# A change to a kernel

A Trainium2 kernel in raw Bass. Each change is traced through the code before it is run; then its result is given, and at the end why.

## The inputs

From the reference program:

~~~python
kernel_name = 'mk_adj_resnorm_d4_adj_r2_64a9f6'
~~~

The reference program's inputs, by name, type and shape:

~~~text
x: float32 [64, 128, 128]
adj: int32 [64, 128, 128]
nodemask: float32 [64, 128]
L0_gnn_W_fwd: float32 [128, 128]
L0_gnn_W_bwd: float32 [128, 128]
L0_gnn_W_loop: float32 [128, 128]
L0_gnn_Wg_fwd: float32 [128, 128]
L0_gnn_Wg_bwd: float32 [128, 128]
L0_gnn_Wg_loop: float32 [128, 128]
L0_gnn_b_fwd: float32 [39, 128]
L0_gnn_b_bwd: float32 [39, 128]
L0_gnn_b_loop: float32 [1, 128]
L0_gnn_bg_fwd: float32 [39, 128]
L0_gnn_bg_bwd: float32 [39, 128]
L0_gnn_bg_loop: float32 [1, 128]
L1_gnn_W: float32 [128, 128]
L1_gnn_a_1: float32 [128, 1]
L1_gnn_a_2: float32 [128, 1]
L1_gnn_a_12: float32 [128, 128]
L1_gnn_W_1: float32 [128, 128]
L1_gnn_W_2: float32 [128, 128]
L2_gnn_Wq: float32 [128, 128]
L2_gnn_bq: float32 [128]
L2_gnn_Wk: float32 [128, 128]
L2_gnn_bk: float32 [128]
L2_gnn_Wv: float32 [128, 128]
L2_gnn_bv: float32 [128]
L2_gnn_Wo: float32 [128, 128]
L2_gnn_bo: float32 [128]
L3_gnn_W: float32 [128, 128]
L3_gnn_a: float32 [32]
~~~

## The kernel

This version passes the check below. Parts that the changes do not touch are left out, as marked.

~~~python
from contextlib import ExitStack
import concourse.bass as bass
from concourse import mybir
F32 = mybir.dt.float32
BF16 = mybir.dt.bfloat16
I32 = mybir.dt.int32
ALU = mybir.AluOpType
ACT = mybir.ActivationFunctionType
AX = mybir.AxisListType
GRAPHS, N, D = 64, 128, 128
G = 4
BATCHES = GRAPHS // G
W = G * D
HEADS = 8
# ... lines 15 to 20 left out
MASKED = -1e30
REL_LAST = 40
RELS = REL_LAST - 1
def need(eng, sem, value):
    if not isinstance(value, int) or value > 0:
        eng.wait_ge(sem, value)
def need_or(eng, sem, value, before, count):
    if isinstance(value, int) and value <= 0:
        eng.wait_ge(before, count)
    else:
        eng.wait_ge(sem, value)
def real(b):
    return not isinstance(b, int) or 0 <= b < BATCHES
def every_batch(eng, body, before=False, after=0):
    for b in range(-1 if before else 0, 4):
        body(b, b % 2, b // 2)
    with eng.Fori(2, BATCHES // 2 - 1) as turn:
        body(2 * turn, 0, turn)
        body(2 * turn + 1, 1, turn)
    for b in range(BATCHES - 2, BATCHES + after):
        body(b, b % 2, b // 2)
def build(nc, t, out, layers=4):
    ctx = ExitStack()
    with ctx:
        def sb(name, shape, dt=F32):
            return ctx.enter_context(nc.sbuf_tensor(name, shape, dt))
        sems = {}
        def sem(name):
            if name not in sems:
                sems[name] = ctx.enter_context(nc.semaphore(name))
            return sems[name]
        bank = [ctx.enter_context(nc.psum_tensor(f"bank{i}", [128, 512], F32)) for i in range(8)]
        def cols(i, n=D):
            return slice(i * n, i * n + n)
        identf = sb("identf", [128, 128])
# ... lines 56 to 59 left out
        neghalf = sb("neghalf", [128, G])
        NAT = ["L0_gnn_W_loop", "L0_gnn_Wg_loop", "L1_gnn_W", "L1_gnn_a_12", "L2_gnn_Wq", "L2_gnn_Wk",
               "L2_gnn_Wv", "L2_gnn_Wo", "L3_gnn_W", "L0_gnn_W_fwd", "L0_gnn_Wg_fwd", "L0_gnn_W_bwd",
               "L0_gnn_Wg_bwd"]
        nat_all = sb("nat_all", [128, len(NAT) * 128])
# ... lines 65 to 70 stand in the diff
        bo_row = sb("bo_row", [128, D])
        a3_row = sb("a3_row", [128, 2 * HD])
        w12 = sb("w12", [128, 2 * D])
        w1T = sb("w1T", [128, 128])
        a12T = sb("a12T", [128, 128])
# ... lines 76 to 79 left out
        gT = {k: sb(f"gT_{k}", [128, 128]) for k in ("loop", "fwd", "bwd")}
# ... lines 81 to 87 left out
        wh_w = sb("wh_w", [128, D + 2 * HEADS])
        X = sb("X", [128, GRAPHS * D])
        mask1 = sb("mask1", [128, GRAPHS * N], BF16)
        mask2 = sb("mask2", [128, GRAPHS * N], BF16)
        top = sb("top", [128, BATCHES])
        topmost = sb("topmost", [128, 1])
# ... lines 94 to 100 stand in the diff
        bn = [sb(f"bn{s}", [128, G * 6]) for s in range(2)]
        mv = [sb(f"mv{s}", [128, G * 2]) for s in range(2)]
        ln = [sb(f"ln{s}", [128, 3 * G]) for s in range(2)]
        loopm = [sb(f"loopm{s}", [128, W]) for s in range(2)]
        hg = [sb(f"hg{s}", [128, 2 * W]) for s in range(2)]
        vals = [sb(f"vals{s}", [128, W]) for s in range(2)]
        uT = [hg[s][:, 0:W] for s in range(2)]
        y2 = [hg[s][:, W:2 * W] for s in range(2)]
        lk = [sb(f"lk{s}", [128, W]) for s in range(2)]
        e1 = [loopm[s] for s in range(2)]
        small_t = [vals[s] for s in range(2)]
        pT1 = [sb(f"pT1{s}", [128, W]) for s in range(2)]
        elu = [sb(f"elu{s}", [128, W]) for s in range(2)]
        nm1 = [sb(f"nm1{s}", [128, G]) for s in range(2)]
        den1 = [sb(f"den1{s}", [128, G]) for s in range(2)]
        rd1 = [sb(f"rd1{s}", [128, G]) for s in range(2)]
# ... lines 117 to 122 stand in the diff
        t3 = [sb(f"t3{i}", [128, HQ * N]) for i in range(2)]
        nmx = [sb(f"nmx{i}", [128, HQ]) for i in range(4)]
        den = [sb(f"den{i}", [128, HQ]) for i in range(4)]
        rd = [sb(f"rd{i}", [128, HQ]) for i in range(4)]
        rd3 = [sb(f"rd3{i}", [128, HEADS]) for i in range(2)]
        oT = [sb(f"oT{i}", [128, 2 * N]) for i in range(2)]
        eT = [sb(f"eT{s}", [128, W], BF16) for s in range(2)]
        er = sb("er", [128, G * 2 * HEADS])
        ep = sb("ep", [128, G * 128], BF16)
        block = ctx.enter_context(nc.Block())
        def v3(ap, a):
            return ap.rearrange("p (a c) -> p a c", a=a)
        def over(ap, shape):
# ... lines 136 to 141 stand in the diff
        def add(dst, lhsT, rhs=None, after=-1):
            prep.append((dst, lhsT, rhs, after))
            return len(prep) - 1
        for k in ("loop", "fwd", "bwd"):
# ... lines 146 to 151 stand in the diff
        p = add(a12T[:], nat["L1_gnn_a_12"])
        p = add(a12w[:], a12T[:], w1T[:], p)
        add(bil[:], w1T[:], a12w[:], p)
        add(qT_w[:], nat["L2_gnn_Wq"])
        add(kT_w[:], nat["L2_gnn_Wk"])
# ... lines 157 to 163 stand in the diff
        gbias = lk[0][:, 0:4 * D]
        gsum = kexp[:, 0:GRAPHS * D]
        rel = sb("rel", [128, 1])
        gmv, gbn, gln = mv[0][:, 0:2], bn[0][:, 0:6], ln[0][:, 0:3]
        STEPS = GRAPHS * (RELS + 1)
        def if_general(eng, body):
            eng.wait_ge(sem("flag_set"), 1)
            value = eng.value_load(flag[0:1, 0:1], min_val=0, max_val=1)
            with eng.If(value > 0):
                eng.wait_ge(sem("L0_norm_done"), BATCHES)
                body(eng)
                eng.wait_ge(sem("G_kept"), 16 * GRAPHS)
        def general_steps(eng, step, bias=None):
# ... lines 177 to 179 left out
            with eng.Fori(0, RELS) as r:
                if bias:
                    bias(r)
                with eng.Fori(0, GRAPHS) as g:
                    step(GRAPHS * (r + 1) + g, g, False, r)
        def general_sync(sp):
            def body(sp):
                def bias(r):
                    sp.wait_ge(sem("G_hg"), GRAPHS * (r + 1))
                    for i, n in enumerate(("b_fwd", "bg_fwd", "b_bwd", "bg_bwd")):
                        src = t[f"L0_gnn_{n}"][bass.ds(r, 1), :].rearrange("a d -> (a d)").partition_broadcast(128)
                        sp.dma_start(gbias[:, cols(i)], src).then_inc(sem("G_bias"), 16)
                def load(i, g, loop, r):
                    need(sp, sem("G_sum"), i)
                    sp.dma_start(gx, t["x"][bass.ds(g, 1)].rearrange("g n d -> (g n) d")).then_inc(sem("G_x"), 16)
                    sp.dma_start(ga, t["adj"][bass.ds(g, 1)].rearrange("g n d -> (g n) d")).then_inc(sem("G_adj"), 16)
                general_steps(sp, load, bias)
                def again(g):
                    sp.wait_ge(sem("G_sum"), STEPS)
                    need(sp, sem("G_y"), g)
                    sp.dma_start(gx, t["x"][bass.ds(g, 1)].rearrange("g n d -> (g n) d")).then_inc(sem("G_x"), 16)
                    sp.wait_ge(sem("G_norm"), g + 1)
                    sp.dma_start(X[:, bass.ts(g, D)], xn[0][:, 0:D]).then_inc(sem("G_kept"), 16)
                for s in range(2):
                    sp.wait_ge(sem(f"L0_kept{s}"), 16 * BATCHES // 2)
                again(0)
                with sp.Fori(1, GRAPHS) as g:
# ... lines 207 to 218 stand in the diff
                dve.wait_ge(sem("G_rel"), 2)
                def bias(r):
                    dve.wait_ge(sem("G_onehot"), GRAPHS * (r + 1))
                    dve.wait_ge(sem("G_bias"), 64 * (r + 1))
                    nc.vector.tensor_scalar(rel[:], rel[:], 1.0, None, ALU.add).then_inc(sem("G_rel"), 1)
                def step(i, g, loop, r):
                    dve.wait_ge(sem("G_adj"), 16 * (i + 1))
                    nc.vector.tensor_copy(gaf, ga).then_inc(sem("G_adjf"), 1)
                    dve.wait_ge(sem("G_T_mm"), i + 1)
                    nc.vector.tensor_copy(gxT, bank[0][:, 0:128]).then_inc(sem("G_xT"), 1)
                    if not loop:
                        dve.wait_ge(sem("G_rel"), r + 3)
                        nc.vector.tensor_scalar(onehot[:, 0:N], bank[1][:, 0:N], rel[:], None, ALU.is_equal)
                    nc.vector.tensor_scalar(onehot[:, N:2 * N], gaf, rel[:], None, ALU.is_equal).then_inc(sem("G_onehot"), 1)
                    dve.wait_ge(sem("G_hg_mm"), i + 1)
                    if loop:
                        nc.vector.tensor_tensor(ghg[:, 0:2 * D], bank[2][:, 0:2 * D], hg_bias[:], ALU.add).then_inc(sem("G_hg"), 1)
                    else:
                        nc.vector.tensor_tensor(ghg, bank[2][:], gbias, ALU.add).then_inc(sem("G_hg"), 1)
                    dve.wait_ge(sem("G_gate"), i + 1)
                    n = 1 if loop else 2
                    h = v3(ghg, 4)
                    nc.vector.tensor_tensor(v3(gvals, 2)[:, 0:n, :], h[:, 0:2 * n:2, :], h[:, 1:2 * n:2, :], ALU.mult)\
                      .then_inc(sem("G_vals"), 1)
                    dve.wait_ge(sem("G_z_mm"), i + 1)
                    total = gsum[:, bass.ts(g, D)]
                    if loop:
                        nc.vector.tensor_copy(total, bank[3][:, 0:D]).then_inc(sem("G_sum"), 1)
                    else:
                        nc.vector.tensor_tensor(total, bank[3][:, 0:D], total, ALU.add).then_inc(sem("G_sum"), 1)
                general_steps(dve, step, bias)
                def norm(g):
# ... lines 251 to 261 left out
                    nc.vector.tensor_scalar(gln[:, 1:2], gmv[:, 1:2], EPS, None, ALU.add).then_inc(sem("G_stats"), 1)
# ... lines 263 to 266 left out
        def general_act(act):
            def body(act):
                def step(i, g, loop, r):
                    act.wait_ge(sem("G_hg"), i + 1)
                    gate = v3(ghg, 4)[:, 1:(2 if loop else 4):2, :]
                    nc.scalar.activation(gate, gate, ACT.Sigmoid).then_inc(sem("G_gate"), 1)
                general_steps(act, step)
            if_general(act, body)
        def general_pe(pe):
            pe.wait_ge(sem("top_set"), 1)
            nc.tensor.transpose(bank[7][0:1, 0:128], topmost[:], identf[:]).then_inc(sem("top_mm"), 1)
            def body(pe):
                def step(i, g, loop, r):
                    mm = nc.tensor.matmul
                    pe.wait_ge(sem("G_x"), 16 * (i + 1))
                    pe.wait_ge(sem("G_adjf"), i + 1)
                    nc.tensor.transpose(bank[0][:, 0:128], gx, identf[:])
                    nc.tensor.transpose(bank[1][:, 0:128], gaf, identf[:]).then_inc(sem("G_T_mm"), 1)
                    pe.wait_ge(sem("G_onehot"), i + 1)
                    if loop:
                        mm(bank[2][:, 0:2 * D], gxT, hg_w["loop"][:], start=True, stop=True).then_inc(sem("G_hg_mm"), 1)
                    else:
                        mm(bank[2][:, 0:2 * D], gxT, hg_w["fwd"][:], start=True, stop=True)
                        mm(bank[2][:, 2 * D:4 * D], gxT, hg_w["bwd"][:], start=True, stop=True).then_inc(sem("G_hg_mm"), 1)
                    pe.wait_ge(sem("G_vals"), i + 1)
                    if loop:
                        mm(bank[3][:, 0:D], onehot[:, N:2 * N], gvals[:, 0:D], start=True, stop=True).then_inc(sem("G_z_mm"), 1)
                    else:
                        mm(bank[3][:, 0:D], onehot[:, 0:N], gvals[:, 0:D], start=True, stop=False)
                        mm(bank[3][:, 0:D], onehot[:, N:2 * N], gvals[:, D:2 * D], start=False, stop=True).then_inc(sem("G_z_mm"), 1)
                general_steps(pe, step)
            if_general(pe, body)
        def general_pool(pool):
            def body(pool):
                def norm(g):
# ... lines 302 to 305 left out
                    nc.gpsimd.tensor_scalar(xn[0][:, 0:D], yb[0][:, 0:D], gln[:, 0:1], gln[:, 2:3], ALU.add, ALU.mult)\
                      .then_inc(sem("G_norm"), 1)
                norm(0)
                with pool.Fori(1, GRAPHS) as g:
                    norm(g)
            if_general(pool, body)
# ... lines 312 to 323 stand in the diff
                    sp.dma_start(x_of(b), xn[s][:]).then_inc(sem(f"L{L}_kept{s}"), 16)
                else:
                    sp.dma_start(out[bass.ts(b, G)].rearrange("g n d -> n g d"), v3(xn[s][:], G))\
                      .then_inc(sem(f"L{L}_kept{s}"), 16)
            def layer(L, load, lag):
                def both(b, s, turn):
                    if real(b):
                        load(b, s, turn)
                    if real(b - lag):
                        keep(L, b - lag, (s + lag) % 2, turn)
                every_batch(sp, both)
                for b in range(BATCHES, BATCHES + lag):
                    both(b, b % 2, b // 2)
# ... lines 337 to 343 stand in the diff
                        sp.wait_ge(sem(f"L{L}_xT_mm"), free)
# ... lines 345 to 351 stand in the diff
                    layer(L, stage(L), lag)
            for s in range(2):
                sp.wait_ge(sem(f"L{layers - 1}_kept{s}"), 16 * BATCHES // 2)
        def norm_pow(pool, L, b, s, turn):
            if isinstance(b, int) and b < 2:
                if L > 0:
                    pool.wait_ge(sem(f"L{L - 1}_kept{s}"), 16 * BATCHES // 2)
# ... lines 359 to 363 left out
        def norm_scale(L, s, graphs):
            for g in graphs:
                last = nc.gpsimd.tensor_scalar(xn[s][:, cols(g)], yb[s][:, cols(g)], ln[s][:, g:g + 1],
                                               ln[s][:, 2 * G + g:2 * G + g + 1], ALU.add, ALU.mult)
            if g == G - 1:
                last.then_inc(sem(f"L{L}_norm_done"), 1)
        def norm_pool(pool, L, b, s, turn):
            norm_pow(pool, L, b, s, turn)
            norm_scale(L, s, range(G))
        def y_slot_free(dve, L, b):
            if isinstance(b, int) and b < 2:
                if L > 0:
                    dve.wait_ge(sem(f"L{L - 1}_norm_done"), BATCHES - 1 + b)
            else:
                dve.wait_ge(sem(f"L{L}_norm_done"), b - 1)
        def stats_nodes(dve, L, b, s, graphs):
            dve.wait_ge(sem(f"L{L}_y_done"), b + 1)
            for g in graphs:
                nc.vector.bn_stats(bn[s][:, cols(g, 6)], yb[s][:, cols(g)])
        def stats_done(dve, L, s):
            dve.drain()
            for g in range(G):
                nc.vector.bn_aggr(mv[s][:, cols(g, 2)], bn[s][:, cols(g, 6)])
            dve.drain()
            m = v3(mv[s][:], G)
            nc.vector.tensor_scalar(ln[s][:, 0:G], m[:, :, 0], -1.0, None, ALU.mult)
            nc.vector.tensor_scalar(ln[s][:, G:2 * G], m[:, :, 1], EPS, None, ALU.add)\
              .then_inc(sem(f"L{L}_stats_done"), 1)
        def stats_dve(dve, L, b, s):
            stats_nodes(dve, L, b, s, range(G))
            stats_done(dve, L, s)
# ... lines 395 to 400 stand in the diff
            nc.gpsimd.memset(neghalf[:], -0.5).then_inc(sem("pool_set"), 1)
            steps = 1
            pool.wait_ge(sem("pool_set"), steps)
            def select(out_, pattern, base, op=ALU.not_equal, fill=1.0, step=1):
                nonlocal steps
                nc.gpsimd.affine_select(out=out_, in_=out_, compare_op=op, fill=fill, base=base,
                                        pattern=pattern, channel_multiplier=step).then_inc(sem("pool_set"), 1)
                steps += 1
                pool.wait_ge(sem("pool_set"), steps)
            select(identf[:], [[-1, 128]], 0)
            nc.gpsimd.tensor_copy(identb[:], identf[:]).then_inc(sem("ident"), 1)
            select(headmask[:], [[-HD, HEADS]], 0, ALU.is_ge, 0.0)
            select(headmask[:], [[HD, HEADS]], HD - 1, ALU.is_ge, 0.0, -1)
            for part in range(3):
# ... lines 415 to 430 stand in the diff
            if layers > 2:
                def layer2(b, s, turn):
                    if real(b + 1):
                        pool.wait_ge(sem("L2_k"), b + 2)
                        need(pool, sem("L2_s_mm"), UNITS * b)
                        nc.gpsimd.tensor_tensor(kexp[:, cols((1 - s) * HEADS, W)], kT[:],
                                                headmask[:, 0:1].broadcast_to([128, W]), ALU.mult)
                        for h in range(1, HEADS):
                            last = nc.gpsimd.tensor_scalar(kexp[:, cols((1 - s) * HEADS + h, W)], kT[:],
                                                           headmask[:, h:h + 1], 1.0, ALU.mult, ALU.mult)
                        last.then_inc(sem("L2_kexp"), 1)
                    if real(b - 1):
                        norm_pool(pool, 2, b - 1, 1 - s, turn - 1 + s)
                every_batch(pool, layer2, before=True, after=1)
            if layers > 3:
                def layer3(b, s, turn):
                    for u in range(UNITS):
                        if real(b):
                            pool.wait_ge(sem("L3_max"), UNITS * b + u + 1)
                            nc.gpsimd.tensor_tensor(v3(P[u % 4][:], HQ), v3(P[u % 4][:], HQ),
                                                    nmx[u % 4][:].unsqueeze(2).broadcast_to([128, HQ, N]), ALU.add)\
# ... lines 452 to 457 left out
                every_batch(pool, layer3, after=2)
        @block.scalar
        def _(act):
            def row(ap, n):
# ... lines 462 to 470 stand in the diff
                      (a3_row[:], row(t["L3_gnn_a"], 2 * HD))]
# ... lines 472 to 487 stand in the diff
                    act.wait_ge(sem("L1_max"), b)
                    need(act, sem("L1_pT_mm"), b - 2)
                    for g in range(G):
                        last = nc.scalar.activation(e1[1 - s][:, cols(g)], lk[1 - s][:, cols(g)], ACT.Exp,
                                                    bias=nm1[1 - s][:, g:g + 1], accum_out=den1[1 - s][:, g:g + 1])
                    last.then_inc(sem("L1_exp"), 1)
                if real(b - 2):
                    act.wait_ge(sem("L1_z_mm"), b - 1)
                    need(act, sem("L1_y_done"), b - 3)
                    nc.scalar.activation(elu[s][:], bank[5][:], ACT.Relu, scale=-1.0).then_inc(sem("L1_neg"), 1)
                    act.wait_ge(sem("L1_neg"), b - 1)
                    nc.scalar.activation(elu[s][:], elu[s][:], ACT.Exp, scale=-1.0).then_inc(sem("L1_elu_exp"), 1)
                if real(b):
                    act.wait_ge(sem("L1_u_mm"), b + 1)
                    nc.scalar.activation(uT[s], bank[1][:], ACT.Identity, bias=wa1[:, 0:1]).then_inc(sem("L1_uT"), 1)
                    act.wait_ge(sem("L1_y2_mm"), b + 1)
                    nc.scalar.copy(y2[s], bank[3][:]).then_inc(sem("L1_y2"), 1)
                if real(b - 1):
                    act.wait_ge(sem("L1_pT_mm"), b)
                    need(act, sem("L1_z_mm"), b - 2)
                    nc.scalar.copy(pT1[1 - s][:], bank[4][:]).then_inc(sem("L1_pT"), 1)
# ... lines 509 to 512 left out
            if layers > 1:
                every_batch(act, layer1, after=2)
            def copy_pT(L, b, u, lag):
                bb, uu = b + (u - lag) // UNITS, (u - lag) % UNITS
                if real(bb):
                    act.wait_ge(sem(f"L{L}_pT_mm"), UNITS * bb + uu + 1)
                    need(act, sem(f"L{L}_pv_mm"), UNITS * bb + uu - 1)
                    nc.scalar.copy(pT[uu % 2][:], bank[2 + uu % 2][:]).then_inc(sem(f"L{L}_pT"), 1)
            def copy_oT(L, b, u, lag):
                if (u - lag) % 2 == 0:
                    bb, g = b + (u - lag) // UNITS, (u - lag) % UNITS // 2
                    if real(bb):
                        act.wait_ge(sem(f"L{L}_pv_mm"), UNITS * bb + 2 * g + 2)
                        need(act, sem(f"L{L}_out_mm"), G * bb + g - 1)
                        nc.scalar.copy(oT[g % 2][:], bank[6][:, cols(g % 2, 2 * N)]).then_inc(sem(f"L{L}_oT"), 1)
            def layer2(b, s, turn):
                for u in range(UNITS):
# ... lines 530 to 535 left out
                    if real(b):
# ... lines 537 to 539 left out
                        for j in range(HQ):
                            last = nc.scalar.activation(P[u % 4][:, cols(j)], bank[u % 2][:, cols(j)], ACT.Exp,
                                                        bias=nmx[u % 4][:, j:j + 1], accum_out=den[u % 4][:, j:j + 1])
# ... lines 543 to 546 left out
            def layer3(b, s, turn):
                for u in range(UNITS):
# ... lines 549 to 559 left out
                    if real(b + 1):
                        if u == 1:
                            act.wait_ge(sem("L3_xT_mm"), b + 2)
                            need(act, sem("L3_wh_mm"), b + 1)
                            nc.scalar.copy(xT[1 - s][:], bank[4][:]).then_inc(sem("L3_xT"), 1)
                        if u == 5:
                            act.wait_ge(sem("L3_split"), 6 * (b + 1) + 1)
                            need(act, sem("L3_pv_mm"), UNITS * b)
                            for i in range(2):
                                last = nc.scalar.copy(
                                    vx[1 - s][:, cols(i, 2 * HEADS * HP)].rearrange("p (g h c) -> p g h c", g=2, h=HEADS)[:, :, :, 0:HD],
                                    v3(bank[4 + i][:], 2)[:, :, 0:D].rearrange("p g (h c) -> p g h c", h=HEADS))
                            last.then_inc(sem("L3_wh"), 1)
                        if u == 7:
                            act.wait_ge(sem("L3_eT_mm"), b + 2)
                            need(act, sem("L3_s_mm"), UNITS * b)
                            nc.scalar.copy(eT[1 - s][:], bank[5][:].bitcast(BF16)[:, 0:W]).then_inc(sem("L3_eT"), 1)
            if layers > 3:
                every_batch(act, layer3, before=True, after=1)
        @block.vector
# ... lines 580 to 589 stand in the diff
            for half in range(2):
# ... lines 591 to 631 stand in the diff
                    dve.wait_ge(sem("L1_xT_mm"), b + 1)
                    need(dve, sem("L1_z_mm"), b - 1)
                    nc.vector.tensor_copy(xT[s][:], bank[0][:]).then_inc(sem("L1_xT"), 1)
                if real(b - 1):
                    dve.wait_ge(sem("L1_exp"), b)
                    nc.vector.reciprocal(rd1[1 - s][:], den1[1 - s][:]).then_inc(sem("L1_rden"), 1)
                    dve.wait_ge(sem("L1_rden"), b)
                    nc.vector.tensor_tensor(v3(e1[1 - s][:], G), v3(e1[1 - s][:], G),
                                            rd1[1 - s][:].unsqueeze(2).broadcast_to([128, G, N]),
                                            ALU.mult).then_inc(sem("L1_p"), 1)
                if real(b - 2):
                    dve.wait_ge(sem("L1_elu_exp"), b - 1)
                    nc.vector.scalar_tensor_tensor(elu[s][:], bank[5][:], 0.0, elu[s][:], ALU.max, ALU.add)\
                      .then_inc(sem("L1_elu"), 1)
                    y_slot_free(dve, 1, b - 2)
                    dve.wait_ge(sem("L1_elu"), b - 1)
                    nc.vector.scalar_tensor_tensor(yb[s][:], elu[s][:], -1.0, x_of(b - 2), ALU.add, ALU.add)\
                      .then_inc(sem("L1_y_done"), 1)
                    stats_dve(dve, 1, b - 2, s)
                if real(b):
# ... lines 652 to 655 left out
                    nc.vector.tensor_reduce(nm1[s][:], v3(lk[s][:], G), AX.X, ALU.max, negate=True).then_inc(sem("L1_max"), 1)
            if layers > 1:
                every_batch(dve, layer1, after=2)
            def layer2(b, s, turn):
                for u in range(UNITS):
# ... lines 661 to 666 left out
                    if u == 2 and real(b + 1):
                        dve.wait_ge(sem("L2_xT_mm"), b + 2)
                        need(dve, sem("L2_v_mm"), b)
                        nc.vector.tensor_copy(xT[1 - s][:], bank[4][:]).then_inc(sem("L2_xT"), 1)
                    if u == 4 and real(b + 1):
                        dve.wait_ge(sem("L2_k_mm"), b + 2)
                        need(dve, sem("L2_kexp"), b + 1)
                        nc.vector.tensor_scalar(kT[:], bank[5][:], qk_bias[:, 1:2], None, ALU.add).then_inc(sem("L2_k"), 1)
                    if u == 0 and real(b):
                        dve.wait_ge(sem("L2_v_mm"), b + 1)
                        need(dve, sem("L2_pv_mm"), UNITS * (b - 1))
                        nc.vector.tensor_tensor(
# ... lines 679 to 681 left out
                            ALU.add).then_inc(sem("L2_v"), 1)
# ... lines 683 to 704 left out
            def split_e(dve, b, n):
                def part(k):
                    return v3(ep[:], G)[:, :, 32 * k:32 * k + 2 * HEADS]
                rest = v3(er[:], G)
# ... lines 709 to 721 left out
            def layer3(b, s, turn):
                for u in range(UNITS):
# ... lines 724 to 738 left out
                    if u % 2 == 0:
                        bb, g = b + (u - 8) // UNITS, u // 2
                        if real(bb):
                            o = bank[7][:, cols(g % 2, 2 * N)].rearrange("p (h c) -> p h c", h=HEADS)
                            dve.wait_ge(sem("L3_out_mm"), G * bb + g + 1)
                            if g == 0:
                                y_slot_free(dve, 3, bb)
                            nc.vector.reciprocal(rd3[g % 2][:], o[:, :, HD]).then_inc(sem("L3_rden"), 1)
                            dve.wait_ge(sem("L3_rden"), G * bb + g + 1)
                            nc.vector.tensor_tensor(v3(yb[1 - s][:, cols(g)], HEADS), o[:, :, 0:HD],
                                                    rd3[g % 2][:].unsqueeze(2).broadcast_to([128, HEADS, HD]), ALU.mult)\
                              .then_inc(sem("L3_out"), 1)
                    if u == 7 and real(b - 1):
                        dve.wait_ge(sem("L3_out"), G * b)
                        nc.vector.tensor_tensor(yb[1 - s][:], yb[1 - s][:], x_of(b - 1), ALU.add)\
# ... lines 754 to 759 left out
                        if u == 5:
                            stats_done(dve, 3, s)
            if layers > 3:
                every_batch(dve, layer3, before=True, after=2)
        @block.tensor
# ... lines 765 to 808 stand in the diff
                    pe.wait_ge(sem("L1_pT"), b - 1)
                    need(pe, sem("L1_elu"), b - 2)
                    for g in range(G):
                        mm(bank[5][:, cols(g)], xT[s][:, cols(g)], w12[:, 0:D], start=True, stop=False)
                        last = mm(bank[5][:, cols(g)], pT1[s][:, cols(g)], y2[s][:, cols(g)], start=False, stop=True)
                    last.then_inc(sem("L1_z_mm"), 1)
                if real(b):
                    pe.wait_ge(sem(f"L1_staged{s}"), 16 * (turn + 1))
                    need(pe, sem("L1_xT"), b)
                    transposes(bank[0], xs[s], G).then_inc(sem("L1_xT_mm"), 1)
                    pe.wait_ge(sem("L1_xT"), b + 1)
                    need(pe, sem("L1_uT"), b)
                    mm(bank[1][:], bil[:], xT[s][:], start=True, stop=True).then_inc(sem("L1_u_mm"), 1)
                    need_or(pe, sem("L1_y2"), b, sem("L0_y_done"), BATCHES)
                    for g in range(G):
                        last = mm(bank[3][:, cols(g)], xT[s][:, cols(g)], w12[:, D:2 * D], start=True, stop=True)
# ... lines 825 to 829 left out
                if real(b):
                    need(pe, sem("L1_leaky"), b)
                    mm(bank[2][:], identb[:], mask1[:, bass.ts(b, W)], start=True, stop=False)
                    for g in range(G):
                        mm(bank[2][:, cols(g)], xT[s][:, cols(g)], wa2[:], start=False, stop=False)
# ... lines 835 to 862 left out
            def layer2(b, s, turn):
                for u in range(UNITS):
                    if real(b):
# ... lines 866 to 873 left out
                        mm(bank[u % 2][:], qT[s][:, cols(g)], kh, start=False, stop=True).then_inc(sem("L2_s_mm"), 1)
                    if real(b + 1):
                        if u == 1:
                            pe.wait_ge(sem(f"L2_staged{1 - s}"), 16 * (turn + 1 if s == 0 else turn + 2))
                            need(pe, sem("L2_q"), b + 1)
                            transposes(bank[4], xs[1 - s], G).then_inc(sem("L2_xT_mm"), 1)
                        if u == 3:
                            pe.wait_ge(sem("L2_xT"), b + 2)
                            need_or(pe, sem("L2_v"), b + 1, sem("L1_elu"), BATCHES)
                            mm(bank[5][:], kT_w[:], xT[1 - s][:], start=True, stop=True).then_inc(sem("L2_k_mm"), 1)
                        if u == 5:
                            mm(bank[4][:], qT_w[:], xT[1 - s][:], start=True, stop=True).then_inc(sem("L2_q_mm"), 1)
# ... lines 886 to 904 left out
            def layer3(b, s, turn):
                for u in range(UNITS):
# ... lines 907 to 919 left out
                    if real(b + 1):
                        if u == 0:
                            pe.wait_ge(sem(f"L3_staged{1 - s}"), 16 * (turn + 1 if s == 0 else turn + 2))
                            need(pe, sem("L3_wh"), b + 1)
                            transposes(bank[4], xs[1 - s], G).then_inc(sem("L3_xT_mm"), 1)
# ... lines 925 to 938 left out
                    if u % 2 == 1:
                        bb, g = b + (u - 7) // UNITS, (u - 7) % UNITS // 2
                        if real(bb):
                            pe.wait_ge(sem("L3_oT"), G * bb + g + 1)
                            need_or(pe, sem("L3_out"), G * bb + g, sem("L2_out"), BATCHES)
                            transposes(bank[7][:, cols(g % 2, 2 * N)], oT[g % 2], 2).then_inc(sem("L3_out_mm"), 1)
# ... lines 945 to 960 left out
~~~

## The check

Each version is built for the chip and then run in the instruction-level simulator with its race detector on. The run must end, and the outputs must be finite and agree with the reference within bounds. A version can fail by a data race, a semaphore race, a deadlock, NaN or inf, wrong values, a read of memory that it has not written, or a refusal by the build. The simulator fills memory that was never written with NaN and refuses most reads of bytes that still belong to an earlier tile. The race detector takes semaphore waits and drains, with what follows from them, as order. Queue order serves between TensorE's matmuls and transposes, except in the row-tile case below; on another engine it does not order a compute instruction's write after an earlier compute instruction's read, whatever the distance. It also counts as data races, when nothing orders them, two engines on one PSUM bank and 32-partition quadrant, reads included; two matmuls from different row tiles of one tiling mode into one bank and quadrant; and two Pool instructions in which different Q7 cores both read or both write the same 16 partitions, the cores being counted from each operand's start partition. A wait on an engine's compute instruction covers its earlier compute instructions. Most reads of SBUF or PSUM bytes last written under another tensor's name are refused, padding included.

## Change 1, to the kernel above

~~~diff
--- before.py
+++ after.py
@@ -65,6 +65,11 @@
         nat = {n: nat_all[:, cols(i)] for i, n in enumerate(NAT)}
         hg_w = {k: sb(f"hg_w_{k}", [128, 2 * D]) for k in ("loop", "fwd", "bwd")}
         hg_bias = sb("hg_bias", [128, 2 * D])
+        bias_rest = sb("bias_rest", [128, 2 * D])
+        bias_part = sb("bias_part", [128, 2 * D], BF16)
+        bias3 = sb("bias3", [128, 4 * D], BF16)
+        ones = sb("ones", [128, 128], BF16)
+        minus_one = sb("minus_one", [128, 1])
         a_cols = sb("a_cols", [128, 2])
         qk_bias = sb("qk_bias", [128, 3])
         bv_row = sb("bv_row", [128, D])
@@ -94,7 +99,6 @@
         toprow = sb("toprow", [1, 1])
         flag = sb("flag", [1, 1], I32)
         xs = [sb(f"xs{s}", [128, W]) for s in range(2)]
-        adj = [sb(f"adj{s}", [128, W], I32) for s in range(2)]
         xT = [sb(f"xT{s}", [128, W]) for s in range(2)]
         xn = [sb(f"xn{s}", [128, W]) for s in range(2)]
         yb = [sb(f"yb{s}", [128, W]) for s in range(2)]
@@ -117,6 +121,7 @@
         qT = [uT[s] for s in range(2)]
         kT = sb("kT", [128, W])
         kexp = sb("kexp", [128, 2 * HEADS * W])
+        adj = kexp[:].bitcast(I32)
         vx = [sb(f"vx{s}", [128, G * HEADS * HP]) for s in range(2)]
         P = [sb(f"P{i}", [128, HQ * N]) for i in range(4)]
         pT = [sb(f"pT{i}", [128, HQ * N]) for i in range(2)]
@@ -136,6 +141,8 @@
             return ap.broadcast_to(shape)
         def x_of(b):
             return X[:, bass.ts(b, W)]
+        def adj_of(b):
+            return adj[:, bass.ts(b, W)]
         def heads_of(mask, b, g):
             return mask[:, bass.ts(G * b + g, N)].unsqueeze(1).broadcast_to([128, HQ, N])
         prep = []
@@ -146,6 +153,8 @@
             add(hg_w[k][:, 0:D], nat[f"L0_gnn_W_{k}"])
             p = add(gT[k][:], nat[f"L0_gnn_Wg_{k}"])
             add(hg_w[k][:, D:2 * D], nat[f"L0_gnn_W_{k}"], gT[k][:], p)
+            if k == "loop":
+                first = len(prep)
         p = add(w1T[:], nat["L1_gnn_W"])
         add(wa1[:], w1T[:], a_cols[:, 0:1].broadcast_to([128, 128]), p)
         add(wa2[:], w1T[:], a_cols[:, 1:2].broadcast_to([128, 128]), p)
@@ -157,7 +166,23 @@
         add(vT_w[:], nat["L2_gnn_Wv"])
         add(woT_pad[:, 0:D], wo_pad[:, 0:D])
         add(woT_pad[:, D:2 * D], wo_pad[:, D:2 * D])
-        gx, ga = xs[0][:, 0:D], adj[0][:, 0:N]
+        def prep_dve(dve, steps):
+            for i in steps:
+                dst = prep[i][0]
+                dve.wait_ge(sem("prep_mm"), i + 1)
+                nc.vector.tensor_copy(dst, bank[4 + i % 4][:, 0:dst.shape[-1]]).then_inc(sem("prep"), 1)
+        def prep_pe(pe, steps):
+            for i in steps:
+                dst, lhsT, rhs, after = prep[i]
+                need(pe, sem("prep"), max(after + 1, i - 3))
+                o = bank[4 + i % 4][:, 0:128]
+                if rhs is None:
+                    last = nc.tensor.transpose(o, lhsT, identf[:])
+                else:
+                    last = nc.tensor.matmul(o, lhsT, rhs, start=True, stop=True)
+                last.then_inc(sem("prep_mm"), 1)
+            pe.wait_ge(sem("prep"), steps[-1] + 1)
+        gx, ga = xs[0][:, 0:D], sb("ga", [128, N], I32)[:]
         gaf, gxT = yb[0][:, 0:N], xT[0][:, 0:D]
         onehot = pT1[0][:, 0:2 * N]
         ghg, gvals = hg[0][:, 0:4 * D], vals[0][:, 0:2 * D]
@@ -207,12 +232,10 @@
                     again(g)
             if_general(sp, body)
         def general_dve(dve):
-            dve.wait_ge(sem("L0_masks_done"), BATCHES)
-            nc.vector.tensor_reduce(topmost[:], top[:], AX.X, ALU.max).then_inc(sem("top_set"), 1)
             dve.wait_ge(sem("top_mm"), 1)
             nc.vector.tensor_reduce(toprow[:], bank[7][0:1, 0:128], AX.X, ALU.max).then_inc(sem("top_set"), 1)
             dve.wait_ge(sem("top_set"), 2)
-            nc.vector.tensor_scalar(flag[:], toprow[:], 2.0, None, ALU.is_ge).then_inc(sem("flag_set"), 1)
+            nc.vector.tensor_scalar(flag[:], toprow[:], 1.0, None, ALU.is_ge).then_inc(sem("flag_set"), 1)
             def body(dve):
                 nc.vector.memset(rel[:], 1.0).then_inc(sem("G_rel"), 1)
                 nc.vector.memset(gvals, 0.0).then_inc(sem("G_rel"), 1)
@@ -312,12 +335,23 @@
         @block.sync
         def _(sp):
             def load(b, s, turn):
-                need(sp, sem("L0_y_done"), b - 1)
-                need(sp, sem("L0_masks_done"), b - 1)
-                sp.dma_start(v3(xs[s][:], G), t["x"][bass.ts(b, G)].rearrange("g n d -> n g d"))\
+                need(sp, sem(f"x_loaded{s}"), 16 * turn)
+                sp.dma_start(v3(x_of(b), G), t["x"][bass.ts(b, G)].rearrange("g n d -> n g d"))\
                   .then_inc(sem(f"x_loaded{s}"), 16)
-                sp.dma_start(v3(adj[s][:], G), t["adj"][bass.ts(b, G)].rearrange("g n m -> n g m"))\
+                need(sp, sem(f"adj_loaded{s}"), 16 * turn)
+                sp.dma_start(v3(adj_of(b), G), t["adj"][bass.ts(b, G)].rearrange("g n m -> n g m"))\
                   .then_inc(sem(f"adj_loaded{s}"), 16)
+            def stage0(b, s, turn):
+                sp.wait_ge(sem(f"x_loaded{s}"), 16 * (turn + 1))
+                need(sp, sem("L0_xT_mm"), b - 1)
+                sp.dma_start(xs[s][:], x_of(b)).then_inc(sem(f"L0_staged{s}"), 16)
+            def layer0(b, s, turn):
+                if real(b + 2):
+                    load(b + 2, s, turn + 1)
+                if real(b + 1):
+                    stage0(b + 1, 1 - s, turn + s)
+                if real(b - 2):
+                    keep(0, b - 2, s, turn - 1)
             def keep(L, b, s, turn):
                 sp.wait_ge(sem(f"L{L}_norm_done"), b + 1)
                 if L < layers - 1:
@@ -337,7 +371,7 @@
             def stage(L):
                 def load(b, s, turn):
                     if isinstance(b, int) and b < 2:
-                        sp.wait_ge(sem("L0_y_done" if L == 1 else f"L{L - 1}_xT_mm"), BATCHES - 1 + b)
+                        sp.wait_ge(sem(f"L{L - 1}_xT_mm"), BATCHES - 1 + b)
                         free = None
                     else:
                         free = sp.snap(b - 1)
@@ -345,7 +379,9 @@
                     sp.wait_ge(sem(f"L{L - 1}_kept{s}"), 16 * (turn + 1))
                     sp.dma_start(xs[s][:], x_of(b)).then_inc(sem(f"L{L}_staged{s}"), 16)
                 return load
-            layer(0, load, 2)
+            load(0, 0, 0)
+            load(1, 1, 0)
+            every_batch(sp, layer0, before=True, after=2)
             general_sync(sp)
             for L, lag in ((1, 4), (2, 4), (3, 4)):
                 if L < layers:
@@ -395,6 +431,8 @@
         @block.gpsimd
         def _(pool):
             nc.gpsimd.memset(identf[:], 0.0)
+            nc.gpsimd.memset(ones[:], 1.0)
+            nc.gpsimd.memset(minus_one[:], -1.0)
             nc.gpsimd.memset(sel1[:], 0.0)
             nc.gpsimd.memset(sel2[:], 0.0)
             nc.gpsimd.memset(headmask[:], 1.0)
@@ -415,16 +453,7 @@
                 select(sel2[:].rearrange("p (h c) -> p h c", h=HEADS), [[-1, HEADS], [0, 128]], -32 * part)
                 select(sel1[:].rearrange("p (h c) -> p h c", h=HEADS), [[-1, HEADS], [0, 128]], -32 * part - HEADS)
             nc.gpsimd.memset(ep[:], 0.0).then_inc(sem("pool_ready"), 1)
-            def layer0(b, s, turn):
-                pool.wait_ge(sem("L0_gate"), b + 1)
-                need(pool, sem("L0_z_mm"), b - 1)
-                hgv = v3(hg[s][:], 2 * G)
-                nc.gpsimd.tensor_tensor(v3(vals[s][:], G), hgv[:, 0:2 * G:2, :], hgv[:, 1:2 * G:2, :], ALU.mult)\
-                  .then_inc(sem("L0_vals"), 1)
-                if real(b - 1):
-                    norm_pool(pool, 0, b - 1, 1 - s, turn - 1 + s)
-            every_batch(pool, layer0)
-            norm_pool(pool, 0, BATCHES - 1, 1, BATCHES // 2 - 1)
+            every_batch(pool, lambda b, s, turn: norm_pool(pool, 0, b, s, turn))
             general_pool(pool)
             if layers > 1:
                 every_batch(pool, lambda b, s, turn: norm_pool(pool, 1, b, s, turn))
@@ -462,9 +491,11 @@
                 return ap.rearrange("a n -> (a n)").partition_broadcast(128) if len(ap.shape) == 2 else ap.partition_broadcast(128)
             def col(ap):
                 return ap.rearrange("n a -> n a") if len(ap.shape) == 2 else ap.unsqueeze(1)
-            loads = [(nat[n], t[n][:, :]) for n in NAT]
-            loads += [(hg_bias[:, 0:D], row(t["L0_gnn_b_loop"], D)), (hg_bias[:, D:2 * D], row(t["L0_gnn_bg_loop"], D)),
-                      (a_cols[:, 0:1], col(t["L1_gnn_a_1"])), (a_cols[:, 1:2], col(t["L1_gnn_a_2"])),
+            for dst, src in ((nat["L0_gnn_W_loop"], t["L0_gnn_W_loop"][:, :]), (nat["L0_gnn_Wg_loop"], t["L0_gnn_Wg_loop"][:, :]),
+                             (hg_bias[:, 0:D], row(t["L0_gnn_b_loop"], D)), (hg_bias[:, D:2 * D], row(t["L0_gnn_bg_loop"], D))):
+                act.dma_start(dst, src).then_inc(sem("L0_params"), 16)
+            loads = [(nat[n], t[n][:, :]) for n in NAT[2:]]
+            loads += [(a_cols[:, 0:1], col(t["L1_gnn_a_1"])), (a_cols[:, 1:2], col(t["L1_gnn_a_2"])),
                       (w12[:, 0:D], t["L1_gnn_W_1"][:, :]), (w12[:, D:2 * D], t["L1_gnn_W_2"][:, :]),
                       (qk_bias[:, 0:1], col(t["L2_gnn_bq"])), (qk_bias[:, 1:2], col(t["L2_gnn_bk"])),
                       (bv_row[:], row(t["L2_gnn_bv"], D)), (bo_row[:], row(t["L2_gnn_bo"], D)),
@@ -472,16 +503,25 @@
             for dst, src in loads:
                 act.dma_start(dst, src).then_inc(sem("params"), 16)
             sems["n_params"] = 16 * len(loads)
+            act.wait_ge(sem("pool_set"), 1)
+            def layer0(b, s, turn):
+                if real(b + 1):
+                    act.wait_ge(sem("L0_xT_mm"), b + 2)
+                    need(act, sem("L0_hg_mm"), b)
+                    nc.scalar.copy(xT[1 - s][:], bank[0][:]).then_inc(sem("L0_xT"), 1)
+                if real(b):
+                    act.wait_ge(sem(f"adj_loaded{s}"), 16 * (turn + 1))
+                    nc.scalar.activation(elu[s][:], adj_of(b), ACT.Relu, bias=minus_one[:],
+                                         accum_out=top[:, bass.ds(b, 1)]).then_inc(sem("L0_top"), 1)
+                    act.wait_ge(sem("L0_hg_mm"), b + 1)
+                    need(act, sem("L0_vals"), b - 1)
+                    for i in range(2):
+                        last = nc.scalar.activation(v3(hg[s][:, cols(i, 2 * D)], 2),
+                                                    v3(bank[1 + 3 * s + i][:], 4)[:, 1:4:2, :], ACT.Sigmoid)
+                    last.then_inc(sem("L0_gate"), 1)
+            every_batch(act, layer0, before=True)
             act.wait_ge(sem("params"), 16 * len(loads))
             nc.scalar.mul(qk_bias[:, 2:3], qk_bias[:, 0:1], HD ** -0.5).then_inc(sem("bq_scaled"), 1)
-            def layer0(b, s, turn):
-                act.wait_ge(sem("L0_xT_mm"), b + 1)
-                need(act, sem("L0_hg_mm"), b - 1)
-                nc.scalar.copy(xT[s][:], bank[0][:]).then_inc(sem("L0_xT"), 1)
-                act.wait_ge(sem("L0_hg"), b + 1)
-                g = v3(hg[s][:], 2 * G)[:, 1:2 * G:2, :]
-                nc.scalar.activation(g, g, ACT.Sigmoid).then_inc(sem("L0_gate"), 1)
-            every_batch(act, layer0)
             general_act(act)
             def layer1(b, s, turn):
                 if real(b - 1):
@@ -580,10 +620,44 @@
         def _(dve):
             for s in range(2):
                 nc.vector.memset(vx[s][:], 0.0)
+            nc.vector.memset(bias3[:], 0.0)
             nc.vector.memset(wo_pad[:], 0.0).then_inc(sem("dve_set"), 1)
             dve.wait_ge(sem("dve_set"), 1)
             for s in range(2):
                 nc.vector.memset(vx[s][:].rearrange("p (a c) -> p a c", c=HP)[:, :, HD:HD + 1], 1.0)
+            dve.wait_ge(sem("L0_params"), 64)
+            rest = hg_bias
+            for part in range(3):
+                row = slice(32 * part, 32 * part + 1)
+                nc.vector.tensor_copy(bias_part[:], rest[:]).then_inc(sem("bias_split"), 1)
+                dve.wait_ge(sem("bias_split"), 2 * part + 1)
+                for i in range(2):
+                    nc.vector.tensor_copy(bias3[row, cols(i, 2 * D)], bias_part[row, :])
+                nc.vector.tensor_tensor(bias_rest[:], rest[:], bias_part[:], ALU.subtract).then_inc(sem("bias_split"), 1)
+                dve.wait_ge(sem("bias_split"), 2 * part + 2)
+                rest = bias_rest
+            prep_dve(dve, range(first))
+            def layer0(b, s, turn):
+                if real(b):
+                    dve.wait_ge(sem(f"adj_loaded{s}"), 16 * (turn + 1))
+                    need(dve, sem("L0_z_mm"), b - 1)
+                    nc.vector.tensor_scalar(loopm[s][:], adj_of(b), 1.0, None, ALU.is_equal)
+                    nc.vector.tensor_scalar(mask1[:, bass.ts(b, W)], adj_of(b), 0.0, MASKED, ALU.is_le, ALU.mult)
+                    nc.vector.tensor_scalar(mask2[:, bass.ts(b, W)], adj_of(b), 0.0, MASKED, ALU.is_equal, ALU.mult)
+                    dve.wait_ge(sem("L0_gate"), b + 1)
+                    for i in range(2):
+                        last = nc.vector.tensor_tensor(v3(vals[s][:, cols(i, 2 * D)], 2), v3(bank[1 + 3 * s + i][:], 4)[:, 0:4:2, :],
+                                                       v3(hg[s][:, cols(i, 2 * D)], 2), ALU.mult)
+                    last.then_inc(sem("L0_vals"), 1)
+                if real(b - 1):
+                    dve.wait_ge(sem("L0_z_mm"), b)
+                    y_slot_free(dve, 0, b - 1)
+                    nc.vector.scalar_tensor_tensor(yb[1 - s][:], bank[3][:], 0.0, x_of(b - 1), ALU.max, ALU.add)\
+                      .then_inc(sem("L0_y_done"), 1)
+                    stats_dve(dve, 0, b - 1, 1 - s)
+            every_batch(dve, layer0, after=1)
+            dve.wait_ge(sem("L0_top"), BATCHES)
+            nc.vector.tensor_reduce(topmost[:], top[:], AX.X, ALU.max).then_inc(sem("top_set"), 1)
             dve.wait_ge(sem("params"), sems["n_params"])
             nc.vector.tensor_copy(v3(wo_pad[:], HEADS)[:, :, 0:HD], v3(nat["L2_gnn_Wo"], HEADS))\
               .then_inc(sem("wo_padded"), 1)
@@ -591,41 +665,13 @@
                 nc.vector.tensor_tensor(v3(a3_prod[:, cols(half)], HEADS), v3(nat["L3_gnn_W"], HEADS),
                                         a3_row[:, cols(half, HD)].unsqueeze(1).broadcast_to([128, HEADS, HD]), ALU.mult)\
                   .then_inc(sem("dve_set"), 1)
+            nc.vector.tensor_copy(wh_w[:, 0:D], nat["L3_gnn_W"])
             dve.wait_ge(sem("dve_set"), 3)
             nc.vector.tensor_reduce(a3_sum[:], v3(a3_prod[:], 2 * HEADS), AX.X, ALU.add).then_inc(sem("dve_set"), 1)
             dve.wait_ge(sem("dve_set"), 4)
-            nc.vector.tensor_copy(wh_w[:, 0:D], nat["L3_gnn_W"])
             nc.vector.tensor_copy(wh_w[:, D:D + HEADS], a3_sum[:, HEADS:2 * HEADS])
             nc.vector.tensor_copy(wh_w[:, D + HEADS:], a3_sum[:, 0:HEADS])
-            for i, (dst, *_) in enumerate(prep):
-                dve.wait_ge(sem("prep_mm"), i + 1)
-                nc.vector.tensor_copy(dst, bank[i % 4][:, 0:dst.shape[-1]]).then_inc(sem("prep"), 1)
-            def l0_front(b, s, turn):
-                dve.wait_ge(sem(f"adj_loaded{s}"), 16 * (turn + 1))
-                need(dve, sem("L0_z_mm"), b - 1)
-                nc.vector.tensor_scalar(loopm[s][:], adj[s][:], 1.0, None, ALU.is_equal).then_inc(sem("L0_loopm"), 1)
-                nc.vector.tensor_scalar(mask1[:, bass.ts(b, W)], adj[s][:], 0.0, MASKED, ALU.is_le, ALU.mult)
-                nc.vector.tensor_scalar(mask2[:, bass.ts(b, W)], adj[s][:], 0.0, MASKED, ALU.is_equal, ALU.mult)
-                nc.vector.tensor_reduce(top[:, bass.ds(b, 1)], adj[s][:], AX.X, ALU.max).then_inc(sem("L0_masks_done"), 1)
-                dve.wait_ge(sem("L0_hg_mm"), b + 1)
-                need(dve, sem("L0_vals"), b - 1)
-                for i in range(2):
-                    last = nc.vector.tensor_tensor(
-                        v3(hg[s][:, cols(i, W)], 2), v3(bank[1 + i][:], 2),
-                        hg_bias[:].unsqueeze(1).broadcast_to([128, 2, 2 * D]), ALU.add)
-                last.then_inc(sem("L0_hg"), 1)
-            def l0_back(b, s):
-                dve.wait_ge(sem("L0_z_mm"), b + 1)
-                y_slot_free(dve, 0, b)
-                nc.vector.scalar_tensor_tensor(yb[s][:], bank[3][:], 0.0, xs[s][:], ALU.max, ALU.add)\
-                  .then_inc(sem("L0_y_done"), 1)
-                stats_dve(dve, 0, b, s)
-            def layer0(b, s, turn):
-                l0_front(b, s, turn)
-                if real(b - 1):
-                    l0_back(b - 1, 1 - s)
-            every_batch(dve, layer0)
-            l0_back(BATCHES - 1, 1)
+            prep_dve(dve, range(first, len(prep)))
             general_dve(dve)
             def layer1(b, s, turn):
                 if real(b):
@@ -765,44 +811,37 @@
         def _(pe):
             mm = nc.tensor.matmul
             pe.wait_ge(sem("ident"), 1)
-            pe.wait_ge(sem("params"), sems["n_params"])
-            pe.wait_ge(sem("wo_padded"), 1)
-            for i, (dst, lhsT, rhs, after) in enumerate(prep):
-                need(pe, sem("prep"), max(after + 1, i - 3))
-                o = bank[i % 4][:, 0:128]
-                if rhs is None:
-                    last = nc.tensor.transpose(o, lhsT, identf[:])
-                else:
-                    last = mm(o, lhsT, rhs, start=True, stop=True)
-                last.then_inc(sem("prep_mm"), 1)
-            pe.wait_ge(sem("prep"), len(prep))
-            pe.wait_ge(sem("pool_ready"), 1)
+            pe.wait_ge(sem("L0_params"), 64)
+            prep_pe(pe, range(first))
             def transposes(dst, src, n):
                 for i in range(n):
                     last = nc.tensor.transpose(dst[:, cols(i)], src[:, cols(i)], identf[:])
                 return last
-            def l0_front(b, s, turn):
-                pe.wait_ge(sem(f"x_loaded{s}"), 16 * (turn + 1))
-                need(pe, sem("L0_xT"), b)
-                transposes(bank[0], xs[s], G).then_inc(sem("L0_xT_mm"), 1)
-                pe.wait_ge(sem("L0_xT"), b + 1)
-                need(pe, sem("L0_hg"), b)
-                for g in range(G):
-                    last = mm(bank[1 + g // 2][:, cols(g % 2, 2 * D)], xT[s][:, cols(g)], hg_w["loop"][:], start=True, stop=True)
-                last.then_inc(sem("L0_hg_mm"), 1)
-            def l0_back(b, s):
-                pe.wait_ge(sem("L0_vals"), b + 1)
-                pe.wait_ge(sem("L0_loopm"), b + 1)
-                need(pe, sem("L0_y_done"), b)
-                for g in range(G):
-                    last = mm(bank[3][:, cols(g)], loopm[s][:, cols(g)], vals[s][:, cols(g)], start=True, stop=True)
-                last.then_inc(sem("L0_z_mm"), 1)
             def layer0(b, s, turn):
-                l0_front(b, s, turn)
+                if real(b):
+                    pe.wait_ge(sem("L0_xT"), b + 1)
+                    need(pe, sem("L0_vals"), b - 1)
+                    for i in range(2):
+                        mm(bank[1 + 3 * s + i][:], ones[:], bias3[:], start=True, stop=False)
+                        for g in range(2):
+                            last = mm(bank[1 + 3 * s + i][:, cols(g, 2 * D)], xT[s][:, cols(2 * i + g)], hg_w["loop"][:],
+                                      start=False, stop=g == 1)
+                    last.then_inc(sem("L0_hg_mm"), 1)
+                if real(b + 1):
+                    pe.wait_ge(sem(f"L0_staged{1 - s}"), 16 * (turn + 1 if s == 0 else turn + 2))
+                    need(pe, sem("L0_xT"), b + 1)
+                    transposes(bank[0], xs[1 - s], G).then_inc(sem("L0_xT_mm"), 1)
                 if real(b - 1):
-                    l0_back(b - 1, 1 - s)
-            every_batch(pe, layer0)
-            l0_back(BATCHES - 1, 1)
+                    pe.wait_ge(sem("L0_vals"), b)
+                    need(pe, sem("L0_y_done"), b - 1)
+                    for g in range(G):
+                        last = mm(bank[3][:, cols(g)], loopm[1 - s][:, cols(g)], vals[1 - s][:, cols(g)], start=True, stop=True)
+                    last.then_inc(sem("L0_z_mm"), 1)
+            every_batch(pe, layer0, before=True, after=1)
+            pe.wait_ge(sem("params"), sems["n_params"])
+            pe.wait_ge(sem("wo_padded"), 1)
+            prep_pe(pe, range(first, len(prep)))
+            pe.wait_ge(sem("pool_ready"), 1)
             general_pe(pe)
             def layer1(b, s, turn):
                 if real(b - 2):
~~~

### Trace

1. Hunks in order.
 - Allocations: adds `bias_rest`, `bias_part`, `bias3`, `ones`, `minus_one`. Drops the two `adj` tiles, and `adj` becomes an int32 view of `kexp`. `adj_of(b)` is a 512-column slice.
 - Prep: split at `first`, on banks 4..7 instead of 0..3. `ga` gets its own tensor.
 - `general_dve`: the `topmost` reduce moves out, and the threshold goes from 2.0 to 1.0.
 - SP: new `load` into X and `adj_of`, new `stage0` from X into `xs`, new `layer0`, and the prologue `load(0, 0, 0)`, `load(1, 1, 0)`, `every_batch(..., before=True, after=2)`. Semaphores `x_loaded{s}`, `adj_loaded{s}`, `L0_staged{s}`.
 - Pool: two memsets added, `L0_vals` product removed.
 - ACT: `L0_params` loads, layer 0 with xT copy, `L0_top` and sigmoid from PSUM.
 - DVE: bias split, masks, product from PSUM, y and stats.
 - PE: bias matmul into banks 1,2 or 4,5, and reordered layer 0.

2. Space. Removed: 2 x 2048 = 4096 B per partition. Added: 1024 + 512 + 1024 + 256 + 4 + 512 = 3332 B. `minus_one` may be padded slightly. The total shrinks. `kexp` has 2*8*512 = 8192 fp32 columns, and 16 batches of 512 int32 columns fill exactly 8192, so `adj_of(15)` ends at the end.

3. Bias split on DVE. Does each read see landed data? `dve.wait_ge(sem("L0_params"), 64)` covers four DMAs. In each part the `bias_part` write is waited with `2 * part + 1`, and the subtract with `2 * part + 2`, so the next `bias_part` write follows both the subtract and the row copies before it. Rows 0, 32 and 64 start on quadrants. `bias3` was zeroed before `dve_set`, which is waited. PE reads `bias3` after `prep` reaches 3, whose increments follow the row copies. Closed.

4. Bias matmul. `ones` times `bias3` sums rows 0, 32, 64 over K=128 and gives the three-way split bias in all 512 columns with `start=True`. The two following matmuls have `start=False` and add onto bits just set. One zero region is one bank, and each bank has its own start. The values are right. `ones` is set by Pool before `ident`, which PE waits on.

5. Banks. First prep steps 0..2 use banks 4,5,6, and `prep_pe` ends with `wait_ge(prep, 3)`, so batch 1's write of banks 4,5 is ordered. For later batches, PE's `need(L0_vals, b-1)` says batch b-2's DVE read is done, and that DVE read itself waited for `L0_gate`, so the ACT read is done too. ACT and DVE read one bank in turn: DVE waits `L0_gate` b+1. Second prep starts after PE has waited `L0_vals` 16. Closed.

6. ACT order. `xT[1-s]` for b+1 is rewritten after `L0_hg_mm` >= b, which covers batch b-1's reads. Is `elu[s]` rewritten without order on ACT itself? Body b first waits `L0_xT_mm` >= b+2. That transpose waited `L0_xT` >= b+1, an increment issued in body b-1, after the `elu` write of body b-2. Closed. `minus_one` is covered by `pool_set` >= 1.

7. DVE. `loopm[s]` and `vals[s]` for b are written after `L0_z_mm` >= b-1, which covers batch b-2. `x_of(b-1)` is read after `L0_z_mm` >= b, which descends from `L0_staged`, which SP issued after waiting for the x load. Intended order holds if each x load happens once.

8. SP prologue by hand. First `load(0, 0, 0)`: turn 0, no wait, X batch 0 and adj batch 0, `x_loaded0` += 16. Then `load(1, 1, 0)`: no wait, `x_of(1)` and `adj_of(1)`, `x_loaded1` += 16, `adj_loaded1` += 16.
 Then `every_batch` with `before=True` runs `for b in range(-1 if before else 0, 4)`, so b=-1 is called with s = -1 % 2 = 1 and turn = -1 // 2 = -1. In `layer0`, `if real(b + 2)` is `real(1)`, true, so `load(b + 2, s, turn + 1)` is `load(1, 1, 0)` once more. Is there a guard? `need(sp, sem(f"x_loaded{s}"), 16 * turn)` has value 0 and emits no wait; the adj one likewise. Batch 1 is therefore loaded twice, back to back.

9. Consequence for the bytes. The first and second DMAs into `x_of(1)` = X columns 512..1023 are both in flight, and no wait stands between them. The Trainium skill's DMA page says two DMAs through one queue are not ordered, and that the completion semaphore is the only order. So the two writes of the same bytes are unordered, and likewise the two writes of `adj_of(1)`. This occurs before any SP wait.

10. Consequence for the counts. b=0 runs `load(2, 0, 1)` with `x_loaded0` >= 16, then `stage0(1)` waits `x_loaded1` >= 16, which either of two unordered increments can meet. b=1: `load(3, 1, 1)` waits `x_loaded1` >= 16. `stage0(3)` waits for 32, which the duplicates alone supply, so batch 3 may be staged before it lands. DVE and ACT waits on `adj_loaded1` slip the same way. This semaphore fault comes after the duplicate DMA issue.

11. Remaining places. `keep(0, b-2)` writes `x_of(b-2)` after `L0_norm_done`, which follows the DVE read. Final b=16,17 only keep batches 14,15. Layer 1's `stage` waits `L0_xT_mm`, which does cover reads of `xs`. `gsum` overwrites adj only after `flag_set`, which follows `L0_top` = 16. No cycle: PE at b=-1 needs `L0_staged0`, which SP supplies at b=-1. The threshold 1.0 matches a row sum of relu(adj-1), nonzero exactly when some entry is 2 or more.

12. Weighing. The duplicated load of batch 1 is certain on every schedule. Its first sign should be two unordered DMA writes to `x_of(1)`. The semaphore race on `x_loaded1` or `adj_loaded1` is a close second, met at a later wait. Wrong values would come later still. The forecast is a data race.

Verdict before the run: it fails with a data race (chance of passing: 4 in 100).

### Result

The version failed with a data race.

~~~text
RaceCondition: Single-core race (core 0)
WRITE(X) without proper synchronization with prior op WRITE(X) that updates x_loaded1 to 16, but this WRITE only waited on x_loaded1 >= 0. Both are SDMA packets (numbered per (queue, engine) ring, over the whole run, in the order their producers registered them): prior is packets on HWDGE queue of SP (qSPDynamicHW) engines 0,1,2,3,4,5,6,7,8,9,10,11,12,13,14,15 (#2 on engine 0); current is packets on HWDGE queue of SP (qSPDynamicHW) engines 0,1,2,3,4,5,6,7,8,9,10,11,12,13,14,15 (#4 on engine 0): same ring (engine 0), but no packet from #2 up to (not including) #4 carries DMB or WB, and a bit on [cut]
Prior Instruction I-54 :  SP DMACopy out=[dt.float32@X_set+512:[[8192, 128], [128, 4], [1, 128]]] in=[dt.float32@in_x_set+65536:[[128, 128], [16384, 4], [1, 128]]] queue=qSPDynamicHW mode=Copy oob_is_err=True cce_op=AluOpType.bypass single_packet=False ant_dge_precooked=True  update:S[x_loaded1]+=16
Current Instruction I-56 :  SP DMACopy out=[dt.float32@X_set+512:[[8192, 128], [128, 4], [1, 128]]] in=[dt.float32@in_x_set+65536:[[128, 128], [16384, 4], [1, 128]]] queue=qSPDynamicHW mode=Copy oob_is_err=True cce_op=AluOpType.bypass single_packet=False ant_dge_precooked=True  update:S[x_loaded1]+=16
~~~

## Trying a fix

Step 8 already found this: I-54 is the prologue's `load(1, 1, 0)`, and I-56 is the one issued by `layer0` at b=-1. Both update `x_loaded1` by 16 and write X from column 512. Batch 1 must be loaded once, so the prologue call goes; batch 0 is not repeated.

~~~diff
--- before.py
+++ after.py
@@ -381,5 +381,4 @@
                 return load
             load(0, 0, 0)
-            load(1, 1, 0)
             every_batch(sp, layer0, before=True, after=2)
             general_sync(sp)
~~~

After the cut, b=-1 to 13 load batches 1 to 15 once each, after the prologue's batch 0. Each `x_loaded` and `adj_loaded` semaphore then ends at 128, and every wait for 16 times a turn counts the intended batches. The adjacency duplicate goes too. No allocation or wait changes. The remaining risk is a second fault hidden behind this early one, in the left-out lines or the int32 `Relu` sum; the printed bank, `elu` and staging orders hold when recounted. Chance of passing: 85 in 100.

The patched version failed with a data race.

~~~text
RaceCondition: Single-core race (core 0)
WRITE(elu1) without proper synchronization with prior op WRITE(elu1) which is Activation instruction #79, but this WRITE is only synchronized with Activation instructions through #78.
Prior Instruction I-1314 : ACT Activation out=[dt.float32@elu1_set:[[512, 128], [1, 512]], dt.float32@top_set:R[Activation_tmp_1312][[16, 128], [1, 1]]] in=[dt.int32@kexp_set:R[Activation_tmp_1308][[8192, 128], [1, 512]], dt.float32@minus_one_set:[[1, 128], [1, 1]], 1, 0] func=ActivationFunctionType.Relu  update:S[L0_top]++1
Current Instruction I-1331 : ACT Activation wait:S[adj_loaded1]>=128 out=[dt.float32@elu1_set:[[512, 128], [1, 512]], dt.float32@top_set+15:[[16, 128], [1, 1]]] in=[dt.int32@kexp_set+7680:[[8192, 128], [1, 512]], dt.float32@minus_one_set:[[1, 128], [1, 1]], 1, 0] func=ActivationFunctionType.Relu  update:S[L0_top]++1
~~~

### A second try, on top of the first

The first fault is gone; the new one was hidden behind it. I-1331, with `top` column 15, is the `Relu` of batch 15. I-1314 is the loop's copy, by the shared buffer `elu1` that of batch 13. ACT is known complete only through #78; I-1314 is #79. Body 14 waits `L0_xT_mm` at 16, whose transposes needed `L0_xT` at 15. That count is the copy at the head of body 13, before its `Relu`. Body 15 lacks the `L0_xT_mm` wait, since `real(16)` is false, and `adj_loaded1` proves nothing about ACT. `L0_vals` at 13 reaches batch 12 only. Step 6 missed this end case. The change's scratch output `elu[s]` set it off. A repair must order each `Relu` after earlier ones: a wait on `L0_top` for b does so and leaves no earlier increment uncounted.

~~~diff
--- before.py
+++ after.py
@@ -511,4 +511,5 @@
                 if real(b):
                     act.wait_ge(sem(f"adj_loaded{s}"), 16 * (turn + 1))
+                    need(act, sem("L0_top"), b)
                     nc.scalar.activation(elu[s][:], adj_of(b), ACT.Relu, bias=minus_one[:],
                                          accum_out=top[:, bass.ds(b, 1)]).then_inc(sem("L0_top"), 1)
~~~

Before the `Relu` of batch b exactly b of them have been issued, so the wait can always be met and adds no cycle. At b=15 it covers batches 0 to 14, hence the write of batch 13. The other double buffers hold at the last batch: `hg[s]` through `L0_vals`, `loopm[s]` and `vals[s]` through `L0_z_mm`. The run had reached batch 15, so the remaining risk lies in the general path, layers 1 to 3, left-out lines and final values. Chance of passing: 82 in 100.

The patched version passed the check.

The run confirms the order on `elu[s]` at b = 15; the patched version was not run on a chip. The wait asks for more than needed. "must order each `Relu` after earlier ones" is false: `elu[s]` alternates, so a wait for b - 1 suffices. "proves nothing about ACT" is false too: it proves earlier ACT work, not batch 13. The first forecast's "orders hold" was wrong for `elu`.

## Why change 1 failed

The Trainium skill's DMA page decides the first fault: between the writes of two DMAs to the same bytes, one queue gives no order, and a wait for the first one's full completion count does. Before the change, `layer(0, load, 2)` called `load` once per batch, with waits on `L0_y_done` and `L0_masks_done`.

For the second fault, the message shows that queue order on ACT does not serve between two writes of the same bytes: a wait or a drain must cover the earlier one. Before the change, layer 0 wrote no `elu`.

A chip would be exposed to the first fault (not run). The duplicate bytes are equal, but the counts run 16 ahead. `stage0(3, 1, 1)` waits for 32, which the two loads of batch 1 already give, so it can copy batch 3 before it lands. The second fault is between two writes of scratch: no printed line of layer 0 reads `elu`, and the sum goes to its own column of `top`. The added wait meets the check's rule and changes no value that the printed code of layer 0 uses.

The trace in hindsight. Steps 8 and 9 decided the first result.

Step 6 is false in its general claim "Body b first waits `L0_xT_mm` >= b+2". That wait stands under `if real(b + 1)`, so b = 15 has none. The first try's run shows that the checker objects to the pair 13 and 15.

Step 10's second fault, the surplus counts on `x_loaded1` and `adj_loaded1`, comes from the same duplicate call and is absent in the patched version. No run tests it separately.

To carry over. When a software pipeline gains a prologue and a loop that starts at b = -1, list every call the first trip makes and check that no load is issued both before the loop and in it. Where a wait stands under `real(b + 1)`, test the last trip for what it then leaves unordered.
